# A change to a kernel

A Trainium2 kernel in Tile. Each change is traced through the code before it is run; then its result is given, and at the end why.

## The inputs

From the reference program:

~~~python
kernel_name = 'mk_adaln_ffn_d1_seqx_r2_54912a'
_drawn_inputs = setup_inputs
def setup_inputs(seed: int=0):
    np.random.seed(seed)
    _w = jnp.asarray
    def _rec_inputs():
        import jax
        import jax.numpy as jnp
        _rk = jax.random.key(seed)
        x = -7.109e-05 + 0.9999 * jax.random.normal(jax.random.fold_in(_rk, 1), (8, 512, 512), jnp.float32)
        _lenS = 512 - jax.random.randint(jax.random.fold_in(_rk, 7), (8,), 0, max(1, 512 // 4) + 1, jnp.int32)
        _lenS2 = 512 - jax.random.randint(jax.random.fold_in(_rk, 8), (8,), 0, max(1, 512 // 4) + 1, jnp.int32)
        cond_512 = 0.0061147 + 1.02565 * jax.random.normal(jax.random.fold_in(_rk, 11), (8, 256), jnp.float32)
        return (x, cond_512)
    x, cond_512 = _rec_inputs()
    def _L0_cond_setup():
        import jax, jax.numpy as jnp
        import numpy as np
        W_DIM = 256
        CLAMP = 256.0
        key = jax.random.key(seed)
        ks = jax.random.split(key, 6)
        B, L, C = (8, 4096, 512)
        return {'x': jax.random.normal(ks[0], (B, L, C), dtype=jnp.float32), 'w': jax.random.normal(ks[1], (B, W_DIM), dtype=jnp.float32), 'weight': jax.random.normal(ks[2], (C, C), dtype=jnp.float32), 'bias': jax.random.normal(ks[3], (C,), dtype=jnp.float32), 'affine_w': jax.random.normal(ks[4], (C, W_DIM), dtype=jnp.float32), 'affine_b': jnp.ones((C,), dtype=jnp.float32)}
    _L0_cond_all = _L0_cond_setup()
    _L0_cond_in = {k: v for k, v in _L0_cond_all.items() if k in ('weight', 'bias', 'affine_w', 'affine_b')}
    del _L0_cond_all
    def _L0_ffn_setup():
        import jax, jax.numpy as jnp
        import numpy as np
        from math import ceil
        CAPACITY_FACTOR = 2.0
        MIN_CAPACITY = 4
        key = jax.random.key(seed)
        ks = jax.random.split(key, 4)
        B, S, D, Di, E = (4, 1024, 512, 2048, 8)
        x = jax.random.normal(ks[0], (B, S, D), dtype=jnp.float32)
        Wr = jax.random.normal(ks[1], (D, E), dtype=jnp.float32) * D ** (-0.5)
        W1 = jax.random.normal(ks[2], (E, D, Di), dtype=jnp.float32) * D ** (-0.5)
        b1 = jnp.zeros((E, Di), dtype=jnp.float32)
        W2 = jax.random.normal(ks[3], (E, Di, D), dtype=jnp.float32) * Di ** (-0.5)
        b2 = jnp.zeros((E, D), dtype=jnp.float32)
        return {'x': x, 'Wr': Wr, 'W1': W1, 'b1': b1, 'W2': W2, 'b2': b2}
    _L0_ffn_all = _L0_ffn_setup()
    _L0_ffn_in = {k: v for k, v in _L0_ffn_all.items() if k in ('Wr', 'W1', 'b1', 'W2', 'b2')}
    del _L0_ffn_all
    return {'x': x, 'cond_512': cond_512, 'L0_cond_weight': _L0_cond_in['weight'], 'L0_cond_bias': _L0_cond_in['bias'], 'L0_cond_affine_w': _L0_cond_in['affine_w'], 'L0_cond_affine_b': _L0_cond_in['affine_b'], 'L0_ffn_Wr': _L0_ffn_in['Wr'], 'L0_ffn_W1': _L0_ffn_in['W1'], 'L0_ffn_b1': _L0_ffn_in['b1'], 'L0_ffn_W2': _L0_ffn_in['W2'], 'L0_ffn_b2': _L0_ffn_in['b2']}
def setup_inputs(seed=0):
    import zlib
    import numpy as np
    out = dict(_drawn_inputs(seed))
    spreads = {'L0_cond_affine_b': (1.0, 0.2), 'L0_ffn_b1': (0.0, 0.272), 'L0_ffn_b2': (0.0, 0.1)}
    factors = {}
    for name, (base, spread) in spreads.items():
        noise = np.random.default_rng([zlib.crc32(name.encode()), seed]).standard_normal(out[name].shape)
        drawn = base * np.exp(spread * noise) if base else spread * noise
        out[name] = jnp.asarray(drawn.astype(out[name].dtype))
    for name, factor in factors.items():
        out[name] = (out[name] * factor).astype(out[name].dtype)
    return out
~~~

## The kernel

This version passes the check below. Parts that the changes do not touch are left out, as marked.

~~~python
import math
from functools import partial
from contextlib import ExitStack
import concourse.bass as bass
import concourse.tile as tile
from concourse import mybir
from concourse._compat import with_exitstack
from concourse.bass_types import dram_disjoint_views
from concourse.masks import make_identity, make_upper_triangular
F32 = mybir.dt.float32
BF16 = mybir.dt.bfloat16
I32 = mybir.dt.int32
AF = mybir.ActivationFunctionType
ALU = mybir.AluOpType
AX = mybir.AxisListType
PSUM = bass.MemoryType.PSUM
DRAM = bass.MemoryType.DRAM
P = 128
CLAMP = 256.0
@with_exitstack
def tile_modulated_expert_choice_ffn(
    ctx: ExitStack,
# ... lines 23 to 29 left out
    wr: bass.AP,
    w1: bass.AP,
    b1T: bass.AP,
    w2: bass.AP,
    b2: bass.AP,
    out: bass.AP,
):
    nc = tc.nc
    B, L, C = x.shape
    W = condT.shape[0]
    E, D, H = w1.shape
    N = B * L
    K = max(4, math.ceil(N * 2.0 / E))
    NT = N // P
    LT = L // P
    CC, WC, DC, HC = C // P, W // P, D // P, H // P
    KG = K // P
    HALF = 512
    GH = HALF // P
    IDLE0, IDLE1, IDLE2 = 9, 8, 16
    GAIN = 1.0 / math.sqrt(W)
    SL = 32
    TB = 32
    LB = L // TB
    YW = D + E
    assert C == D == L == 512 and K == 1024
    out_rows = out.rearrange("b l d -> (b l) d")
    last_rows = dram_disjoint_views(out_rows, KG)
    const = ctx.enter_context(tc.tile_pool(name="const", bufs=1))
    dram = ctx.enter_context(tc.tile_pool(name="dram", bufs=1, space=DRAM))
    wpool = ctx.enter_context(tc.tile_pool(name="weights", bufs=1))
    ps_small = ctx.enter_context(tc.tile_pool(name="ps_small", bufs=1, space=PSUM))
    ps_t = ctx.enter_context(tc.tile_pool(name="ps_t", bufs=2, space=PSUM))
    ps_mm = ctx.enter_context(tc.tile_pool(name="ps_mm", bufs=1, space=PSUM))
    y_dram = dram.tile([N, YW], F32, name="y_dram")
    behind = {}
    def in_order(make, engine="PE"):
        if engine in behind:
            with tc.issue_after(behind[engine].ins):
                behind[engine] = make()
        else:
            behind[engine] = make()
        return behind[engine]
    def idle(n, ps):
        for _ in range(n):
            in_order(partial(nc.tensor.matmul, ps.rearrange("p (a k) -> p a k", k=P), ones,
                             ones.unsqueeze(1).to_broadcast([P, HALF // P, P]), start=True, stop=True))
    ones = const.tile([P, P], BF16, name="ones")
    nc.gpsimd.memset(ones, 1.0)
    idle(IDLE0, ps_mm.tile([P, HALF], F32, tag="c", name="ps_idle0", bufs=2))
    ident = const.tile([P, P], F32, name="ident")
    make_identity(nc, ident)
    upper = const.tile([P, P], BF16, name="upper")
    make_upper_triangular(nc, upper, val=1.0, diag=False)
    NL = P // E
    same = const.tile([P, P], BF16, name="same")
    ahead = const.tile([P, P], BF16, name="ahead")
    with tc.tile_pool(name="init", bufs=1) as init:
        pk = init.tile([P, P], I32, name="pk")
        nc.gpsimd.iota(pk, pattern=[[0, P]], base=0, channel_multiplier=1)
        pm = init.tile([P, P], I32, name="pm")
        nc.gpsimd.iota(pm, pattern=[[1, P]], base=0, channel_multiplier=0)
        ek = init.tile([P, P], I32, name="ek")
        nc.vector.tensor_scalar(ek, pk, E - 1, None, op0=ALU.bitwise_and)
        em = init.tile([P, P], I32, name="em")
# ... lines 95 to 98 left out
    iota_lo = const.tile([P, P], BF16, name="iota_lo")
    nc.gpsimd.iota(iota_lo, pattern=[[1, P]], base=0, channel_multiplier=0,
                   allow_small_or_imprecise_dtypes=True)
    iota_hi = const.tile([P, 2 * KG], BF16, name="iota_hi")
    nc.gpsimd.iota(iota_hi, pattern=[[1, 2 * KG]], base=0, channel_multiplier=0,
                   allow_small_or_imprecise_dtypes=True)
    iota_p = const.tile([P, 1], F32, name="iota_p")
    nc.gpsimd.iota(iota_p, pattern=[[0, 1]], base=0, channel_multiplier=1,
                   allow_small_or_imprecise_dtypes=True)
    iota_t = const.tile([P, NT], BF16, name="iota_t")
    nc.gpsimd.iota(iota_t, pattern=[[P, NT]], base=0, channel_multiplier=0,
                   allow_small_or_imprecise_dtypes=True)
    cont = const.tile([P, 2, P], F32, name="cont")
    nc.gpsimd.memset(cont, 1.0)
    nc.gpsimd.memset(cont[:, :, 0:1], 0.0)
    cont0 = const.tile([P, 2, NT + 1], F32, name="cont0")
    nc.gpsimd.memset(cont0, 1.0)
    nc.gpsimd.memset(cont0[:, :, 0:1], 0.0)
    TOP, RB = 6, 4
    NR = (30 - TOP) // RB
    LO, HI = P // 2, 2 * KG
    M = 1 << RB
    SG = P // M
    ST_G = NT // SG
    pk = const.tile([P, 1], I32, name="pk1")
    nc.gpsimd.iota(pk, pattern=[[0, 1]], base=0, channel_multiplier=1)
    two = const.tile([P, 4], I32, name="two")
    nc.gpsimd.iota(two, pattern=[[1, 4]], base=0, channel_multiplier=0)
    two_bits = const.tile([P, 15, 4], I32, name="two_bits")
    for n in range(15):
        last_digits = nc.vector.tensor_scalar(two_bits[:, n, :], two, 2 * (14 - n), None,
                                              op0=ALU.logical_shift_left)
    S = const.tile([P, NT, E], F32, name="S")
    S0 = const.tile([P, NT], F32, name="S0")
    b1_sb = const.tile([P, E, HC], F32, name="b1_sb")
    bias_sb = const.tile([P, CC], F32, name="bias_sb")
    idx = const.tile([P, E, KG], I32, name="idx")
    NP = 2
    HP = HC // NP
    U = HP // 2
    QD = D // 2
    Q = HALF // 2
    L2 = (1, 2, 7, 3, 4, 5, 6)
    ORDER = """
        1a1 h 1a6 2a1 1a2 h 1a7 1a5 2a6 2a2 w 6a1 1a3 2a7 2a5 1a4 6a6 6a2 5a1 2a3 6a7 6a5 2a4
# ... lines 144 to 149 left out
    def weight_blocks(kind, where, name):
        out = {}
        if kind == "w1":
            out["l2"] = wpool.tile([P, len(L2), 2, U * P], F32, tag="w1_l2", name=f"w1_l2_{name}")
        for (i, j), src in where.items():
            if kind == "w1":
                t = out["l2"][:, L2.index({(0, 0): 1, (1, 0): 2, (1, 1): 3, (0, 1): 7}[i, j]), :, :]
            else:
                t = wpool.tile([P, U, QD], F32, tag=f"{kind}_{i}{j}", name=f"{kind}_{i}{j}_{name}")
            if isinstance(src, list):
                for k in range(4):
                    nc.sync.dma_start(t[k * TB : (k + 1) * TB, :, :], src[k])
            else:
                nc.sync.dma_start(t, src)
            out[i, j] = t
        return out
    def weight_sum_steps(kind, blk, name):
        if kind == "w1":
            t1, t2, t4 = [blk["l2"][:, L2.index(which), :, :] for which in (5, 6, 4)]
        else:
            t1, t2, t4 = [wpool.tile([P, U, QD], F32, tag=f"w2_t{n}", name=f"w2_t{n}_{name}")
                          for n in (1, 2, 4)]
        blk["t1"], blk["t2"], blk["t3"], blk["t4"] = t1, t2, blk[0, 1], t4
        yield nc.vector.tensor_add(t1, blk[0, 0], blk[0, 1])
        yield nc.vector.tensor_add(t2, t1, blk[1, 1])
        yield nc.vector.tensor_add(t4, t2, blk[1, 0])
        yield nc.vector.tensor_add(blk[0, 1], blk[0, 1], blk[1, 1])
    def weight_sums(kind, blk, name):
        for _ in weight_sum_steps(kind, blk, name):
            pass
        if kind == "w1":
            b = {(k, j): blk["l2"][:, :, k, j * Q : (j + 1) * Q] for k in range(2) for j in range(2)}
            t = fx.tile([P, 3, len(L2), Q], F32, tag="w1_sums", name=f"w1_sums_{name}")
            t1, t2, t4 = [t[:, n, :, :] for n in range(3)]
            nc.vector.tensor_add(t1, b[0, 0], b[0, 1])
            nc.vector.tensor_add(t2, t1, b[1, 1])
            nc.vector.tensor_add(t4, t2, b[1, 0])
            nc.vector.tensor_add(b[0, 1], b[0, 1], b[1, 1])
            for m, which in enumerate(L2):
                all_ = {**b, "t1": t1, "t2": t2, "t3": b[0, 1], "t4": t4}
                blk["l2", which] = {n: v[:, m, :] for n, v in all_.items()}
    def load_w1(e, ps):
        where = {}
        for i in range(2):
            for j in range(2):
                h0 = ps * HP * P + j * U * P
                if e:
                    where[i, j] = w1[e, i * 2 * P : (i + 1) * 2 * P, h0 : h0 + U * P].rearrange(
                        "(k p) h -> p k h", p=P)
                else:
                    where[i, j] = [
                        w1[e, k * P + 2 * i * TB : k * P + 2 * (i + 1) * TB,
                           h0 : h0 + U * P].rearrange("(k a) h -> a k h", a=TB) for k in range(4)]
        w1_blocks[e, ps] = weight_blocks("w1", where, f"{e}_{ps}")
    def load_w2(e, ps):
        where = {}
        for i in range(2):
            for j in range(2):
                h0 = ps * HP * P + i * U * P
                where[i, j] = w2[e, h0 : h0 + U * P, j * QD : (j + 1) * QD].rearrange(
                    "(k p) d -> p k d", p=P)
        w2_blocks[e, ps] = weight_blocks("w2", where, f"{e}_{ps}")
    rt0 = ctx.enter_context(tc.tile_pool(name="rt0", bufs=1))
    rt2 = ctx.enter_context(tc.tile_pool(name="rt2", bufs=2))
    def route_first(p1c, reps, topc, last_top):
        R = ps_mm.tile([P, ST_G, P], F32, tag="b", name="ps_R")
        for r in range(ST_G):
            nc.tensor.transpose(R[:, r, :], reps[:, r, :, :].rearrange("p c g -> p (c g)"), ident)
        tot = ps_mm.tile([P, 1 << TOP], F32, tag="c", name="tot_top", bufs=2)
# ... lines 219 to 222 left out
        ok = p1c.tile([P, 1 << TOP], F32, name="ok_top")
        nc.vector.scalar_tensor_tensor(ok, tot, float(K), top.bitcast(F32),
                                       op0=ALU.is_ge, op1=ALU.mult)
        thr = rt2.tile([P, 1], F32, tag="thr0", name="thr_top")
        nc.vector.tensor_reduce(thr, ok, AX.X, ALU.max)
        for n in range(NR):
            cand = rt2.tile([P, 1], I32, tag="cand0", name=f"cand0_{n}")
            nc.vector.tensor_scalar(cand, owns[:, n : n + 1], thr[:, 0:1].bitcast(I32), None,
                                    op0=ALU.bitwise_or)
            mark = p1c.tile([P, ST_G, P], BF16, tag="mark0", name=f"mark0_{n}")
            cnt = rt2.tile([P, 1], F32, tag="cnt0", name=f"cnt0_{n}")
            nc.vector.tensor_scalar(mark, R, cand.bitcast(F32), None, op0=ALU.is_ge, op1=ALU.add,
                                    accum_out=cnt)
            ps = ps_small.tile([P, M], F32, tag="small", name=f"tot0_{n}")
            in_order(partial(nc.tensor.matmul, ps, cnt.to_broadcast([P, P]), of, start=True,
                             stop=True))
            if n > NR - 3:
                idle(4, ps_mm.tile([P, HALF], F32, tag="a", name=f"ps_idle_{n}", bufs=2))
            cands = rt2.tile([P, M], I32, tag="cands0", name=f"cands0_{n}")
            nc.vector.tensor_scalar(cands, digits[:, n, :], thr[:, 0:1].bitcast(I32), None,
                                    op0=ALU.bitwise_or)
            ok = rt2.tile([P, M], F32, tag="ok0", name=f"ok0_{n}")
            nc.vector.scalar_tensor_tensor(ok, ps, float(K), cands.bitcast(F32),
                                           op0=ALU.is_ge, op1=ALU.mult)
            thr = rt2.tile([P, 1], F32, tag="thr0", name=f"thr0_{n}")
            nc.vector.tensor_reduce(thr, ok, AX.X, ALU.max)
        marks = p1c.tile([P, 2, NT], BF16, name="marks0")
# ... lines 250 to 252 left out
        ps = ps_mm.tile([P, 2, 2, NT], F32, tag="a", name="rank0", bufs=2)
# ... lines 254 to 257 left out
        idle(IDLE1, ps_mm.tile([P, HALF], F32, tag="b", name="ps_idle1"))
        tot = p1c.tile([P, 2, NT + 1], F32, name="rtot0")
        nc.gpsimd.memset(tot[:, :, 0:1], 0.0)
        nc.vector.tensor_copy(tot[:, :, 1 : NT + 1], ps[:, 0, :, :])
        run = p1c.tile([P, 2, NT + 1], F32, name="run0")
# ... lines 263 to 266 left out
        need = p1c.tile([P, 1], F32, name="need0")
        nc.vector.tensor_scalar(need, run[:, 0, NT : NT + 1], -1.0, float(K), op0=ALU.mult, op1=ALU.add)
        r = p1c.tile([P, 2, NT], F32, name="r0")
        nc.vector.tensor_tensor(r, run[:, :, 0:NT], ps[:, 1, :, :], ALU.add)
        nc.vector.scalar_tensor_tensor(eq, r[:, 1, :], need[:, 0:1], eq, op0=ALU.is_lt, op1=ALU.mult)
        pos = p1c.tile([P, NT], F32, name="pos0")
# ... lines 273 to 276 left out
        pos_i = p1c.tile([P, NT], I32, name="pos0_i")
        nc.vector.tensor_scalar(pos_i, pos, -1.0, None, op0=ALU.add)
        part = p1c.tile([P, NT], I32, name="part0")
        nc.vector.tensor_scalar(part, pos_i, LO - 1, None, op0=ALU.bitwise_and)
        lo = rt0.tile([P, NT], BF16, name="lo0")
        nc.vector.tensor_copy(lo, part)
        part2 = p1c.tile([P, NT], I32, name="part20")
        nc.vector.tensor_scalar(part2, pos_i, LO.bit_length() - 1, None, op0=ALU.logical_shift_right)
        hi = rt0.tile([P, NT], BF16, name="hi0")
        nc.vector.tensor_copy(hi, part2)
        return lo, hi
    LH = L // 2
    with tc.tile_pool(name="p1c", bufs=1) as p1c, tc.tile_pool(name="p1", bufs=2) as p1, \
            tc.tile_pool(name="p1s", bufs=4) as p1s:
        aff_sb = p1.tile([P, CC, C], F32, tag="y", name="aff_sb", bufs=5)[:, 0:WC, :]
        nc.sync.dma_start(aff_sb, affT.rearrange("(k p) c -> p k c", p=P))
        cond_sb = p1c.tile([P, WC, B], F32, name="cond_sb")
        nc.sync.dma_start(cond_sb, condT.rearrange("(k p) b -> p k b", p=P))
        affb_in = p1c.tile([B, C], F32, name="affb_in")
        nc.scalar.dma_start(affb_in, affbT.rearrange("p n -> (p n)").partition_broadcast(B))
        nc.scalar.activation(cont0[:, 0, 0:1], cont0[:, 0, 0:1], AF.Sqrt)
        top = p1c.tile([P, 1 << TOP], I32, name="top")
        nc.gpsimd.iota(top, pattern=[[1, 1 << TOP]], base=0, channel_multiplier=0)
        nc.vector.tensor_scalar(top, top, 30 - TOP, None, op0=ALU.logical_shift_left)
        digit = p1c.tile([P, M], I32, name="digit")
        nc.gpsimd.iota(digit, pattern=[[1, M]], base=0, channel_multiplier=0)
        own = p1c.tile([P, 1], I32, name="own")
        nc.vector.tensor_scalar(own, pk[:, 0:1], SG.bit_length() - 1, None,
                                op0=ALU.logical_shift_right)
        digits = p1c.tile([P, NR, M], I32, name="digits")
        owns = p1c.tile([P, NR], I32, name="owns")
# ... lines 308 to 312 left out
        of = p1c.tile([P, M], F32, name="of")
        nc.vector.tensor_tensor(of, own.to_broadcast([P, M]), digit, ALU.is_equal)
        reps = p1c.tile([P, ST_G, M, SG], F32, name="reps")
        topc = p1c.tile([P, B, 1 << TOP], BF16, name="topc")
        x_tiles = {}
        def quarters(rows, i):
            return rows[:, i * P : (i + 1) * P].rearrange("(t a) c -> a t c", a=TB)
        def load_x(b):
            if b:
                t = p1.tile([P, LB, P], F32, tag="x", name=f"x_{b}", bufs=4)
                for i in range(4):
                    nc.sync.dma_start(t[i * TB : (i + 1) * TB, :, :], quarters(x[b], i))
            else:
                t = p1.tile([P, LT, C], F32, tag="x", name=f"x_{b}", bufs=4)
                rows = x[b].rearrange("(t p) c -> p t c", p=P)
                for h in range(2):
                    part = slice(h * LT // 2, (h + 1) * LT // 2)
                    nc.sync.dma_start(t[:, part, :], rows[:, part, :])
            x_tiles[b] = t
        load_x(0)
        wa_sb = p1.tile([P, CC, C], F32, tag="y", name="wa_sb", bufs=5)
        for j in range(CC):
            nc.sync.dma_start(wa_sb[:, j, :], weightT.rearrange("(m j) o -> m j o", j=CC)[:, j, :])
        nc.sync.dma_start(bias_sb, biasT)
        wr_in = p1c.tile([P, DC, E], F32, name="wr_in")
        nc.sync.dma_start(wr_in, wr.rearrange("(k p) e -> p k e", p=P))
        load_x(1)
        wt_sb = p1c.tile([P, CC, C], F32, name="wt_sb")
        for i in range(4):
            nc.sync.dma_start(wt_sb[i * TB : (i + 1) * TB, :, :],
                              weightT[i * P : (i + 1) * P, :].rearrange("(j a) o -> a j o", a=TB))
        nc.sync.dma_start(b1_sb.rearrange("p e h -> p (e h)"), b1T)
        load_x(2)
        load_x(3)
        def chunk(v, j):
            return v.rearrange("p (m j) -> p j m", j=CC)[:, j, :]
        def turn_x0(j):
            ps = ps_t.tile([P, L], F32, tag="t", name=f"ps_x{j}")
            for n in range(LT):
                in_order(partial(nc.tensor.transpose, ps[:, n * P : (n + 1) * P],
                                 chunk(x_tiles[0][:, n, :], j), ident))
            return ps
        wr_sb = p1c.tile([P, DC, SL], F32, name="wr_sb")
        nc.gpsimd.memset(wr_sb, 0.0)
        style_ps = ps_mm.tile([P, L], F32, tag="b", name="ps_style")[0:B, :]
        for k in range(WC):
            in_order(partial(nc.tensor.matmul, style_ps, cond_sb[:, k, :], aff_sb[:, k, :],
                             start=(k == 0), stop=(k == WC - 1)))
        style_rows = p1c.tile([B, 2, C], F32, name="style_rows")
# ... lines 362 to 368 left out
        styles = [p1c.tile([P, CC, B], F32, name=f"style{v}") for v in range(2)]
        def turn_style(v):
            ps = ps_small.tile([P, CC, B], F32, tag="small", name=f"ps_styleT{v}")
            for j in range(CC):
                row = style_rows[:, v, :]
                in_order(partial(nc.tensor.transpose, ps[:, j, :],
                                 row[:, j * P : (j + 1) * P] if v else chunk(row, j),
                                 ident[0:B, 0:B]))
            return in_order(partial(nc.vector.tensor_copy, styles[v], ps), "DVE")
        xmTs = {0: p1.tile([P, CC, L], F32, tag="xT", name="xmT_0")}
        turned = {j: turn_x0(j) for j in range(2)}
        turn_style(0)
        wt2 = p1.tile([P, CC, C], F32, tag="y", name="wt2", bufs=5)
        pss = [ps_mm.tile([P, L], F32, tag="c" if o > 1 else "a", name=f"ps_y0_{o}", bufs=2)
               for o in range(DC)]
        dcoef = p1c.tile([P, CC, B], F32, name="dcoef")
        def scale_x0(c):
            in_order(partial(nc.vector.tensor_scalar_mul, xmTs[0][:, c, :], turned[c],
                             styles[0][:, c, 0:1]), "DVE")
        def square(k):
            in_order(partial(nc.vector.tensor_mul, wt2[:, k, :], wa_sb[:, k, :], wa_sb[:, k, :]),
                     "DVE")
        def products(c):
            for o in range(DC):
                in_order(partial(nc.tensor.matmul, pss[o], wa_sb[:, c, o * P : (o + 1) * P],
                                 xmTs[0][:, c, :], start=(c == 0), stop=(c == CC - 1)))
        scale_x0(0)
        style2 = p1c.tile([P, CC, B], F32, name="style2")
# ... lines 397 to 409 left out
        ps = ps_mm.tile([P, L], F32, tag="b", name="ps_dcoef")
# ... lines 411 to 418 left out
        ps = ps_small.tile([P, CC, B], F32, tag="small", name="ps_dcoefT")
# ... lines 420 to 424 left out
        WB = {(k, j): wt_sb[:, 2 * k : 2 * k + 2, j * LH : (j + 1) * LH]
              for k in range(2) for j in range(2)}
        def projection_sums():
            for n in ("t1", "t2", "t4"):
                WB[n] = p1c.tile([P, 2, LH], F32, name=f"wt_{n}")
            nc.vector.tensor_sub(WB["t1"], WB[0, 1], WB[0, 0])
            nc.vector.tensor_sub(WB["t2"], WB[1, 1], WB["t1"])
            nc.vector.tensor_sub(WB["t4"], WB[1, 0], WB["t2"])
            WB["t3"] = WB[0, 1]
            return nc.vector.tensor_sub(WB["t3"], WB[1, 1], WB[0, 1])
        def turn_x(b):
            xmTs[b] = p1.tile([P, CC, L], F32, tag="xT", name=f"xmT_{b}")
# ... lines 437 to 443 left out
            if b % 2:
                two = [wpool.tile([P, U, QD], F32, tag=f"w2_t{n}", name=f"xs{n}_{b}") for n in (1, 2)]
            else:
                two = [wpool.tile([P, U, QD], F32, tag="w2_t4", name=f"xs1_{b}"),
                       p1.tile([P, U, QD], F32, tag="xs2", name=f"xs2_{b}", bufs=1)]
# ... lines 449 to 457 left out
        def score_products(b, yT, chunks, ps=None):
            if ps is None:
                ps = ps_t.tile([P, P], F32, tag="t", name=f"ps_lg{b}")
            for o in chunks:
                for t in range(LT):
                    in_order(partial(nc.tensor.matmul, ps[t * SL : (t + 1) * SL, :], wr_sb[:, o, :],
                                     yT[:, o, t * P : (t + 1) * P],
                                     start=(o == 0), stop=(o == DC - 1), skip_group_check=True))
            return ps
        def score_softmax(b, ps):
            lgT = p1s.tile([P, P], F32, tag="lgT", name=f"lgT_{b}", bufs=2)
            nc.scalar.copy(lgT, ps)
            lg4 = ps_small.tile([P, LT, SL], F32, tag="small", name=f"lg_{b}")
            in_order(partial(nc.tensor.transpose, lg4.rearrange("p t e -> p (t e)"), lgT, ident))
            lg = lg4[:, :, 0:E]
            mx = p1s.tile([P, LT], F32, tag="mx", name=f"mx_{b}")
            nc.vector.tensor_reduce(mx, lg, AX.X, ALU.max)
            ex = p1s.tile([P, LT, E], F32, tag="ex", name=f"ex_{b}")
            nc.vector.tensor_tensor(ex, lg, mx.unsqueeze(2).to_broadcast([P, LT, E]), ALU.subtract)
            nc.scalar.activation(ex, ex, AF.Exp)
            sm = p1s.tile([P, LT], F32, tag="sm", name=f"sm_{b}")
# ... lines 479 to 481 left out
            def scores():
                return nc.vector.tensor_tensor(S[:, here, :], ex,
                                               sm.unsqueeze(2).to_broadcast([P, LT, E]), ALU.mult)
            last = b == B - 1
            if not last:
                scores()
            nc.vector.tensor_mul(S0[:, here], ex[:, :, 0], sm)
            nc.vector.tensor_copy(reps[:, :, :, b],
                                  S0[:, here].unsqueeze(2).to_broadcast([P, ST_G, M]))
            ge = p1s.tile([P, 1 << TOP, LT], BF16, tag="getop", name=f"getop_{b}", bufs=2)
# ... lines 492 to 500 left out
        def store_scores(b):
            nc.gpsimd.dma_start(
                y_dram[b * L : (b + 1) * L, D:YW].rearrange("(t p) e -> p t e", p=P),
                S[:, b * LT : (b + 1) * LT, :])
        def clip(yT, o):
            y = yT[:, o, :]
            return nc.vector.tensor_scalar(y, y, CLAMP, -CLAMP, op0=ALU.min, op1=ALU.max)
        def rows_of_y(b, h, mark):
            if h == 0:
                ytoks[b] = p1.tile([P, LB, P], F32, tag="ytok", name=f"ytok_{b}", bufs=1)
            ytok = ytoks[b]
            for o in range(2 * h, 2 * h + 2):
                with tc.issue_after(mark.ins):
                    nc.vector.transpose(ytok[:, :, o * TB : (o + 1) * TB],
                                    yTs[b][:, o, :].rearrange("p (t b) -> p t b", b=TB))
            if h:
                for i in range(4):
                    nc.gpsimd.dma_start(quarters(y_dram[b * L : (b + 1) * L, :], i),
                                        ytok[i * TB : (i + 1) * TB, :, :])
        ytoks, yTs = {}, {}
        def unit(b, u, yT):
# ... lines 522 to 524 left out
            def bank(tag, bufs):
                return ps_mm.tile([P, L], F32, tag=tag, name=f"ps_y{tag}_{name}", bufs=bufs)[:, 0:LH]
            def mm(ps, left, right, start):
                for k in range(2):
                    in_order(partial(nc.tensor.matmul, ps, WB[right][:, k, u * P : (u + 1) * P],
                                     s[left][:, k, :], start=(start and k == 0), stop=(k == 1),
                                     skip_group_check=True))
            def part(i, j):
                o = 2 * j + u
                return (yT[:, o, i * LH : (i + 1) * LH], dcoef[:, o, b : b + 1],
                        bias_sb[:, o : o + 1])
            def snap(n, j):
                t = p1s.tile([P, LH], F32, tag=f"snap{n}", name=f"snap{n}_{name}", bufs=2)
                _, scale, bias = part(0, j)
                nc.scalar.activation(t, st["a"], AF.Identity, bias=bias, scale=scale)
                return t
            def add(i, j, ps, other):
                to, scale, _ = part(i, j)
                return nc.vector.scalar_tensor_tensor(to, ps, scale, other, op0=ALU.mult, op1=ALU.add)
            def p1_():
                st["a"] = bank("a", 2)
                mm(st["a"], (0, 0), (0, 0), True)
                st["s1"] = snap(1, 0)
            def p2_():
                st["b"] = bank("b", 1)
                mm(st["b"], (0, 1), (1, 0), True)
                add(0, 0, st["b"], st["s1"])
            def p6_():
                mm(st["a"], "s2", "t2", False)
                st["u2"] = snap(2, 0)
            def p7_():
                st["c"] = bank("c", 2)
                mm(st["c"], "s3", "t3", True)
            def p5_():
                mm(st["a"], "s1", "t1", False)
                st["u4"] = snap(4, 1)
                return add(1, 1, st["c"], st["u4"])
            def p4_():
                mm(st["c"], (1, 1), "t4", False)
                add(1, 0, st["c"], st["u2"])
                clip(yT, u)
            def p3_():
                mm(st["a"], "s4", (1, 1), False)
                to, scale, bias = part(0, 1)
                nc.scalar.activation(to, st["a"], AF.Identity, bias=bias, scale=scale)
                return clip(yT, u + 2)
            return [p1_, p2_, p6_, p7_, p5_, p4_, p3_]
        held = []
        summed = None
        for b in range(B):
# ... lines 575 to 578 left out
            if b == 6:
                load_w2(0, 0)
                steps = weight_sum_steps("w1", w1_blocks[0, 0], "0_0")
            yT = p1.tile([P, DC, L], F32, tag="y", name=f"yT_{b}", bufs=5)
            yTs[b] = yT
# ... lines 584 to 594 left out
            for u in range(2):
                with ExitStack() as held_back:
# ... lines 597 to 608 left out
                    if u == 0:
# ... lines 610 to 612 left out
                        lg = score_products(b - 1, yTs[b - 1], range(DC))
                    else:
                        score_softmax(b - 1, lg)
                        store_scores(b - 1)
# ... lines 617 to 629 left out
        for b, yT in late.items():
            ytok = p1.tile([P, LT, D], F32, tag="x", name=f"ytok_{b}", bufs=4)
            for t in range(LT):
                ps = ps_t.tile([P, D], F32, tag="t", name=f"ps_yt{b}_{t}")
# ... lines 634 to 636 left out
                nc.scalar.copy(ytok[:, t, :].rearrange("p (i o a) -> p i o a", i=4, a=TB),
                               ps.rearrange("p (o i a) -> p i o a", i=4, a=TB))
            nc.sync.dma_start(
                y_dram[b * L : (b + 1) * L, 0:D].rearrange("(t p) w -> p t w", p=P), ytok)
    rt = ctx.enter_context(tc.tile_pool(name="rt", bufs=1))
    def route_others():
        spare = gp.tile([P, GH * YW], F32, tag="xg", name="spare")
# ... lines 644 to 646 left out
        ps = ps_t.tile([P, 2, P], F32, tag="t", name="ps_ST")
# ... lines 648 to 651 left out
        def total(count, name):
            n = count.shape[-1]
            ps = ps_small.tile([P, n], F32, tag="small", name=f"tot_{name}")
            nc.tensor.matmul(ps, same, count, start=True, stop=True)
            return ps
        mark = run_
        cand = two_bits[:, 0, :]
        for n in range(15):
            cnt = rt2.tile([P, 3], BF16, tag="cnt", name=f"cnt_{n}")
# ... lines 661 to 664 left out
            ok = rt2.tile([P, 4], F32, tag="ok", name=f"ok_{n}")
# ... lines 666 to 668 left out
            thr = rt2.tile([P, 1], F32, tag="thr", name=f"thr_{n}")
            nc.vector.tensor_reduce(thr, ok, AX.X, ALU.max)
            if n < 14:
                cand = rt2.tile([P, 4], I32, tag="cand", name=f"cand_{n + 1}")
                nc.vector.tensor_scalar(cand, two_bits[:, n + 1, :], thr[:, 0:1].bitcast(I32), None,
                                        op0=ALU.bitwise_or)
        def ranks(mask, name):
# ... lines 676 to 680 left out
            ends = rt.tile([P, 3], BF16, tag="ends", name=f"ends_{name}")
            nc.vector.memset(ends[:, 0:1], 0.0)
            nc.vector.tensor_copy(ends[:, 1:3], run[:, :, P - 1])
            ps = ps_small.tile([P, 2], F32, tag="small", name=f"off_{name}")
# ... lines 685 to 687 left out
            off = rt.tile([P, 2], F32, tag="off", name=f"offs_{name}")
            nc.vector.tensor_copy(off, ps)
            return run, off
        cnt = rt2.tile([P, 1], BF16, tag="cnt", name="cnt_gt")
# ... lines 692 to 694 left out
        need = rt.tile([P, 1], F32, name="need")
        nc.vector.tensor_scalar(need, tot, -1.0, float(K), op0=ALU.mult, op1=ALU.add)
        r_eq, off = ranks(eq, "eq")
        room = rt.tile([P, 2], F32, name="room")
# ... lines 699 to 704 left out
        off1 = rt.tile([P, 2], F32, name="off1")
# ... lines 706 to 709 left out
        ps = ps_t.tile([P, 2, P], F32, tag="t", name="ps_pos")
# ... lines 711 to 717 left out
        lo = rt.tile([P, NT, E], BF16, name="lo")
        nc.vector.tensor_copy(lo, part)
        nc.vector.tensor_scalar(part, pos_i, 7, None, op0=ALU.logical_shift_right)
        hi = rt.tile([P, NT, E], BF16, name="hi")
# ... lines 722 to 724 left out
    def indices(e, room):
        lo, hi = places[e]
        oh = gp.tile([P, 2 * GH * YW], BF16, tag="xg", name=f"oh_{e}")[:, 0 : NT * P].rearrange(
# ... lines 728 to 745 left out
        ps = ps_small.tile([P, 2, KG], F32, tag="small", name=f"ps_idx{e}")
# ... lines 747 to 750 left out
        idx_f = rt2.tile([P, KG], F32, tag="idx_f", name=f"idx_f_{e}")
        nc.vector.tensor_reduce(idx_f, ps.rearrange("p a k -> p k a"), AX.X, ALU.add)
        nc.vector.tensor_copy(idx[:, e, :], idx_f)
    def first_indices():
        lo, hi = places[0]
        hot = gp.tile([P, 2 * GH * YW], BF16, tag="xg", name="hot_0")[:, 0 : NT * HI].rearrange(
# ... lines 757 to 759 left out
        both = gp.tile([P, 2 * GH * YW], BF16, tag="xg", name="oh_0")
# ... lines 761 to 766 left out
        ps = ps_small.tile([P, 2, KG], F32, tag="small", name="ps_idx0")
# ... lines 768 to 778 left out
        idle(IDLE2, ps_mm.tile([P, HALF], F32, tag="b", name="ps_idle2"))
        idx_f = rt2.tile([P, KG], F32, tag="idx_f", name="idx_f_0")
        nc.vector.tensor_reduce(idx_f, ps.rearrange("p a k -> p k a"), AX.X, ALU.add)
        nc.vector.tensor_copy(idx[:, 0, :], idx_f)
    fx = ctx.enter_context(tc.tile_pool(name="fx", bufs=1))
    gp = ctx.enter_context(tc.tile_pool(name="gp", bufs=2))
    sp = ctx.enter_context(tc.tile_pool(name="sp", bufs=2))
    op = ctx.enter_context(tc.tile_pool(name="op", bufs=2))
    gathered, sent = {}, {}
    gains = {}
    def gather(e):
        zs = [gp.tile([P, GH * YW], F32, tag="xg", name=f"xg_{e}_{i}") for i in range(2)]
        for i in range(2):
            rows = dram.tile([HALF, YW], F32, name=f"rows_{e}_{i}")
            z = zs[i][:, 0 : GH * D].rearrange("p (t c) -> p t c", c=P)
            for j in range(GH):
                g = i * GH + j
                to = zs[1][:, j * YW : (j + 1) * YW]
                nc.gpsimd.indirect_dma_start(
                    out=to, out_offset=None, in_=y_dram[:, :],
                    in_offset=bass.IndirectOffsetOnAxis(ap=idx[:, e, g : g + 1], axis=0),
                )
                nc.sync.dma_start(rows[j * P : (j + 1) * P, :], to)
            for q in range(4):
                nc.sync.dma_start(z[q * TB : (q + 1) * TB, :, :],
                                  rows[:, q * P : (q + 1) * P].rearrange("(t a) c -> a t c", a=TB))
            with nc.allow_non_contiguous_dma(reason="512 values"):
                nc.sync.dma_start(gains[e][:, i * GH : (i + 1) * GH],
                                  rows[:, D + e : D + e + 1].rearrange("(g p) o -> p (g o)", p=P))
            gathered[e, i] = z
    def left_sums(a11, a12, a21, a22, s):
        nc.vector.tensor_sub(s["s3"], a11, a21)
        nc.vector.tensor_sub(s["s1"], a22, a21)
        nc.vector.scalar_tensor_tensor(s["s2"], s["s3"], -1.0, a22, op0=ALU.mult, op1=ALU.subtract)
        return nc.vector.scalar_tensor_tensor(s["s4"], s["s2"], -1.0, a12, op0=ALU.mult,
                                              op1=ALU.subtract)
    tokens = {}
    def token_tiles(e):
        l2 = fx.tile([P, len(L2), 2, HALF], F32, tag="x_l2", name=f"x_l2_{e}")
        more = fx.tile([P, 3, len(L2), Q], F32, tag="x_sums", name=f"x_sums_{e}")
        base = {which: l2[:, m, :, :] for m, which in enumerate(L2)}
        xT = {(0, 0): base[1], (0, 1): base[2], (1, 1): base[4],
              (1, 0): more[:, 2, 0:4, :].rearrange("p (k i) t -> p k (i t)", k=2)}
        s = {"s1": base[5], "s2": base[6], "s3": base[7], "s4": base[3]}
        gain = gains.pop(e)
        ngain = fx.tile([P, KG], F32, tag="ngain", name=f"ngain_{e}")
        tokens[e] = ({**s, "11": xT[0, 0], "12": xT[0, 1], "22": xT[1, 1], "l2": l2, "more": more},
                     gain, ngain)
        return xT, s, gain, ngain
    def second_sums(e):
        s = tokens[e][0]
        a = {(i, k): s["l2"][:, :, k, i * Q : (i + 1) * Q] for i in range(2) for k in range(2)}
        s2 = {"s1": a[1, 0], **{f"s{n + 2}": s["more"][:, n, :, :] for n in range(3)}}
        left_sums(a[0, 0], a[0, 1], a[1, 0], a[1, 1], s2)
        for m, which in enumerate(L2):
            all_ = {**s2, "11": a[0, 0], "12": a[0, 1], "22": a[1, 1]}
            s["l2", which] = {n: v[:, m, :] for n, v in all_.items()}
    def prepare(e):
        xT, s, gain, ngain = token_tiles(e)
        for i in range(2):
            xg = gathered.pop((e, i))
            for k in range(2):
                nc.vector.transpose(
                    xT[i, k].rearrange("p j (t b) -> p t j b", b=TB),
                    xg[:, :, 2 * k * TB : 2 * (k + 1) * TB].rearrange("p t (j a) -> p t j a", a=TB))
        nc.vector.tensor_scalar_mul(ngain, gain, -1.0)
        left_sums(xT[0, 0], xT[0, 1], xT[1, 0], xT[1, 1], s)
    def first_tokens(started):
        half = [gp.tile([P, GH * YW], F32, tag="xg", name=f"xg_0_{i}").rearrange(
            "p (g w) -> p g w", w=YW) for i in range(2)]
        for j in range(GH):
            for i in range(2):
                g = i * GH + j
                last = nc.gpsimd.indirect_dma_start(
                    out=half[i][:, j, :], out_offset=None, in_=y_dram[:, :],
                    in_offset=bass.IndirectOffsetOnAxis(ap=idx[:, 0, g : g + 1], axis=0))
        with tc.issue_after(last.ins):
            nc.gpsimd.dma_start(
                out.rearrange("b l d -> b (l d)").rearrange("b (r w) -> (b r) w", r=16),
                x.rearrange("b l d -> b (l d)").rearrange("b (r w) -> (b r) w", r=16))
        xT, s, gain, ngain = token_tiles(0)
        for j in range(GH):
            cols = slice(j * P, (j + 1) * P)
            for i in range(2):
                ps = ps_t.tile([P, DC, P], F32, tag="t", name=f"ps_xg_{i}_{j}")
# ... lines 864 to 866 left out
                for k in range(2):
                    if i:
                        copied = nc.scalar.copy(xT[i, k][:, :, cols], ps[:, 2 * k : 2 * k + 2, :])
                    else:
                        nc.vector.tensor_copy(xT[i, k][:, :, cols], ps[:, 2 * k : 2 * k + 2, :])
            left_sums(*[xT[i, k][:, :, cols] for i in range(2) for k in range(2)],
# ... lines 873 to 879 left out
    def bank(tag, name, bufs):
        return ps_mm.tile([P, HALF], F32, tag=tag, name=f"ps_{tag}_{name}", bufs=bufs)
    def in_turns(units, between, keep=False, behind={}):
        held = []
# ... lines 884 to 905 left out
    def product(ps, lefts, rights, start):
        n = len(lefts)
        for k in range(n):
            nc.tensor.matmul(ps, lefts[k], rights[k], start=(start and k == 0), stop=(k == n - 1),
                             skip_group_check=True)
    def second_level(e, p, which, r, H, third):
        s, blk = tokens[e][0]["l2", which], w1_blocks[e, p]["l2", which]
        name = f"{e}_{p}_{which}{r}"
        if which in (1, 5, 6):
            lie = [sp.tile([P, HALF], F32, tag={1: "snap1", 5: "snap4", 6: "snap2"}[which],
# ... lines 916 to 922 left out
        def mm(tag, left, right, start):
            if start:
                if tag == "a" and third:
                    t = bank("a", f"qa{name}", 2)
                elif tag == "a":
                    t = ps_t.tile([P, HALF], F32, tag="t", name=f"ps_qa{name}")
                else:
                    t = bank(tag, f"q{tag}{name}", 1 if tag == "b" else 2)
                st[tag] = t[:, 0:Q]
            product(st[tag], [blk[right][:, r * P : (r + 1) * P]], [s[left]], start)
        def snap(n, scale=1.0):
            t = sp.tile([P, Q], F32, tag=f"osnap{n}", name=f"q{n}_{name}")
            nc.scalar.mul(t, st["a"], scale)
            return t
        def p1():
            mm("a", "11", (0, 0), True)
            st["s1"] = snap(1)
        def p2():
            mm("b", "12", (1, 0), True)
            return nc.vector.tensor_add(out[0, 0], st["b"], st["s1"])
        def p6():
            mm("a", "s2", "t2", False)
            st["u2"] = snap(2)
        def p7():
            mm("c", "s3", "t3", True)
        def p5():
            mm("a", "s1", "t1", False)
            nc.vector.tensor_sub(out[1, 1], snap(4, -1.0), st["c"])
        def p3():
            mm("a", "s4", (1, 1), False)
            nc.scalar.mul(out[0, 1], st["a"], -1.0)
        def p4():
            mm("c", "22", "t4", False)
            nc.vector.tensor_add(out[1, 0], st["c"], st["u2"])
# ... lines 957 to 960 left out
        held = list(held)
# ... lines 962 to 984 left out
        st, there = {}, set()
        def output(i, j, n, scale=1.0):
            nc.vector.tensor_add(out[i, j], out[i, j], st[n])
            nc.scalar.activation(out[i, j], out[i, j], AF.Gelu, bias=bias[j], scale=scale)
# ... lines 989 to 991 left out
            def can(name, *needs):
                if name in there or not all(n in there for n in needs):
                    return False
                there.add(name)
                return True
# ... lines 997 to 1011 left out
    def hidden_unit(e, p, u, H, early=False):
        blk = w1_blocks[e, p]
# ... lines 1014 to 1017 left out
        def mm(ps, left, right, start):
            s = tokens[e][0]
            product(ps, [blk[right][:, k, u * P : (u + 1) * P] for k in range(2)],
                    [s[left][:, k, :] for k in range(2)], start)
        def second_product():
            st["b"] = bank("b", name, 1)
            mm(st["b"], "12", (1, 0), True)
            return p2()
        def begin(cols):
            s = tokens[e][0]
            for to, left, right in (("a", "11", (0, 0)), ("b", "12", (1, 0))):
                if to not in st:
                    st[to] = bank("c" if u and to == "b" else to, f"{name}_{to}", 1 if to == "b" and not u else 2)
                for k in range(2):
                    in_order(partial(nc.tensor.matmul, st[to][:, cols],
                                     blk[right][:, k, u * P : (u + 1) * P], s[left][:, k, cols],
                                     start=(cols.start == k == 0), stop=(k == 1),
                                     skip_group_check=True))
        def snap(n):
            t = sp.tile([P, HALF], F32, tag=f"snap{n}", name=f"snap{n}_{name}",
                        bufs=2)
            nc.scalar.copy(t, st["a"])
            return t
        def p1():
            if not early:
                st["a"] = bank("a", name, 2)
                mm(st["a"], "11", (0, 0), True)
            st["s1"] = snap(1)
        def p2():
            added = nc.vector.tensor_add(st["b"], st["b"], st["s1"])
            nc.scalar.activation(out[0, 0], st["b"], AF.Gelu, bias=bias[0])
            return added
        def p6():
            mm(st["a"], "s2", "t2", False)
            st["u2"] = snap(2)
        def p7():
            st["c"] = bank("c", name, 2)
            mm(st["c"], "s3", "t3", True)
        def p5():
            mm(st["a"], "s1", "t1", False)
            st["u4"] = snap(4)
            nc.vector.tensor_add(st["u4"], st["u4"], st["c"])
            nc.scalar.activation(out[1, 1], st["u4"], AF.Gelu, bias=bias[1], scale=-1.0)
        def p3():
            mm(st["a"], "s4", (1, 1), False)
            nc.scalar.activation(out[0, 1], st["a"], AF.Gelu, bias=bias[1], scale=-1.0)
        def p4():
            mm(st["c"], "22", "t4", False)
            nc.vector.tensor_add(st["c"], st["c"], st["u2"])
            nc.scalar.activation(out[1, 0], st["c"], AF.Gelu, bias=bias[0])
# ... lines 1068 to 1073 left out
    def out_unit(e, p, v, H, b2_sb):
        _, gain, ngain = tokens[e]
        blk = w2_blocks[e, p]
# ... lines 1077 to 1079 left out
        s = {n: sp.tile([P, HALF], F32, tag=f"snap{t}", name=f"h{n}_{name}").rearrange(
# ... lines 1081 to 1085 left out
        G = [(gain[:, g : g + 1], ngain[:, g : g + 1]) for g in (v, v + GH)]
        o = [op.tile([P, D], F32, tag=f"o{i}", name=f"o{i}_{name}") for i in range(2)]
        st = {}
        def mm(ps, left, right, start):
            product(ps, [s[left][:, k, :] for k in range(U)],
                    [blk[right][:, k, :] for k in range(U)], start)
        def snap(n, scale):
            t = sp.tile([P, QD], F32, tag=f"osnap{n}", name=f"snap{n}_{name}")
            nc.scalar.mul(t, st["a"], scale)
            return t
        def p1():
            st["a"] = bank("a", name, 2)[:, 0:QD]
            mm(st["a"], "11", (0, 0), True)
            st["s1"] = snap(1, G[0][0])
        def p2():
            b = bank("b", name, 1)[:, 0:QD]
            mm(b, "12", (1, 0), True)
            return nc.vector.scalar_tensor_tensor(o[0][:, 0:QD], b, G[0][0], st["s1"],
                                                  op0=ALU.mult, op1=ALU.add)
        def p6():
            mm(st["a"], "s2", "t2", False)
            st["u2"] = snap(2, G[1][0])
        def p7():
            st["c"] = bank("c", name, 2)[:, 0:QD]
            mm(st["c"], "s3", "t3", True)
        def p5():
            mm(st["a"], "s1", "t1", False)
            st["u4"] = snap(4, G[1][1])
            nc.vector.scalar_tensor_tensor(o[1][:, QD:D], st["c"], G[1][1], st["u4"],
                                           op0=ALU.mult, op1=ALU.add)
        def send(i):
            if p == 0:
                nc.vector.scalar_tensor_tensor(o[i], b2_sb, G[i][0], o[i],
                                               op0=ALU.mult, op1=ALU.add)
            g = i * GH + v
            sent["last"] = nc.gpsimd.indirect_dma_start(
                out=last_rows[g] if e == E - 1 else out_rows,
                out_offset=bass.IndirectOffsetOnAxis(ap=idx[:, e, g : g + 1], axis=0),
                in_=o[i][:, :], in_offset=None, compute_op=ALU.add,
            )
        def p3():
            mm(st["a"], "s4", (1, 1), False)
            nc.scalar.mul(o[0][:, QD:D], st["a"], G[0][1])
            send(0)
        def p4():
            mm(st["c"], "22", "t4", False)
            nc.vector.scalar_tensor_tensor(o[1][:, 0:QD], st["c"], G[1][0], st["u2"],
                                           op0=ALU.mult, op1=ALU.add)
            send(1)
        def last_p7():
            p7()
            nc.vector.scalar_tensor_tensor(o[1][:, 0:QD], st["c"], G[1][0], st["u2"],
                                           op0=ALU.mult, op1=ALU.add)
        def last_p4():
            b = bank("b", name + "_p4", 1)[:, 0:QD]
            mm(b, "22", "t4", True)
            nc.vector.scalar_tensor_tensor(o[1][:, 0:QD], b, G[1][0], o[1][:, 0:QD],
                                           op0=ALU.mult, op1=ALU.add)
            send(1)
# ... lines 1145 to 1147 left out
    def fetch(e):
        gains[e] = fx.tile([P, KG], F32, tag="gain", name=f"gain_{e}", bufs=2)
        with tc.issue_after(sent["last"].ins):
            gather(e)
    def sums(kind, blocks, key):
        if key in blocks:
            weight_sums(kind, blocks[key], f"{key[0]}_{key[1]}")
    first_indices()
    gains[0] = fx.tile([P, KG], F32, tag="gain", name="gain_0", bufs=2)
    H = fx.tile([P, U, 2, KG * P], F32, tag="H", name="H_0_0")
    early = [hidden_unit(0, 0, u, H, early=True) for u in range(2)]
    first_tokens([begin for begin, _ in early])
    for e in range(E):
        room = gp.tile([P, GH * YW], F32, tag="xg", name=f"b2_{e}")
        b2_sb = room[:, 0:D]
        nc.sync.dma_start(b2_sb, b2[e, :].partition_broadcast(P))
        for p in range(NP):
            nxt = (e, p + 1) if p + 1 < NP else (e + 1, 0)
            if e or p:
                H = fx.tile([P, U, 2, KG * P], F32, tag="H", name=f"H_{e}_{p}")
# ... lines 1168 to 1190 left out
def kernel(**inputs):
# ... lines 1192 to 1194 left out
    def get(name):
        return np.asarray(inputs[name])
    def columns(a):
        return np.ascontiguousarray(a.reshape(-1, P).T)
# ... lines 1199 to 1213 left out
    for name, a in given.items():
        a = np.ascontiguousarray(a)
        arrays[f"in_{name}"] = a
        args.append(nc.dram_tensor(f"in_{name}", a.shape, mybir.dt.from_np(a.dtype),
                                   kind="ExternalInput").ap())
    args.append(nc.dram_tensor("out_0", given["x"].shape, F32, kind="ExternalOutput").ap())
# ... lines 1220 to 1224 left out
~~~

## The check

Each version is built for the chip and then run in the instruction-level simulator with its race detector on. The run must end, and the outputs must be finite and agree with the reference within bounds. A version can fail by a data race, a semaphore race, a deadlock, NaN or inf, wrong values, a read of memory that it has not written, or a refusal by the build. The simulator fills memory that was never written with NaN and refuses most reads of bytes that still belong to an earlier tile. Tile gives a tile its slot at its first write; tiles of one tag take their slots in the order in which the code first writes them, while other ready work may be reordered; a deadlock over slots is found when the kernel is built.

## Change 1, to the kernel above

~~~diff
--- before.py
+++ after.py
@@ -162,18 +162,30 @@
             else:
                 nc.sync.dma_start(t, src)
             out[i, j] = t
+        if name != "0_0" and not any(isinstance(src, list) for src in where.values()):
+            if kind == "w1":
+                out["t1"] = out["l2"][:, L2.index(5), :, :]
+            else:
+                out["t1"] = wpool.tile([P, U, QD], F32, tag="w2_t1", name=f"w2_t1_{name}")
+            nc.sync.dma_start(out["t1"], where[0, 0])
+            nc.gpsimd.dma_start(out=out["t1"], in_=where[0, 1], accum_op=ALU.add)
+            nc.gpsimd.dma_start(out=out[0, 1], in_=where[1, 1], accum_op=ALU.add)
         return out
     def weight_sum_steps(kind, blk, name):
         if kind == "w1":
             t1, t2, t4 = [blk["l2"][:, L2.index(which), :, :] for which in (5, 6, 4)]
         else:
-            t1, t2, t4 = [wpool.tile([P, U, QD], F32, tag=f"w2_t{n}", name=f"w2_t{n}_{name}")
+            t1, t2, t4 = [blk["t1"] if n == 1 and "t1" in blk else
+                          wpool.tile([P, U, QD], F32, tag=f"w2_t{n}", name=f"w2_t{n}_{name}")
                           for n in (1, 2, 4)]
+        there = "t1" in blk
         blk["t1"], blk["t2"], blk["t3"], blk["t4"] = t1, t2, blk[0, 1], t4
-        yield nc.vector.tensor_add(t1, blk[0, 0], blk[0, 1])
+        if not there:
+            yield nc.vector.tensor_add(t1, blk[0, 0], blk[0, 1])
         yield nc.vector.tensor_add(t2, t1, blk[1, 1])
         yield nc.vector.tensor_add(t4, t2, blk[1, 0])
-        yield nc.vector.tensor_add(blk[0, 1], blk[0, 1], blk[1, 1])
+        if not there:
+            yield nc.vector.tensor_add(blk[0, 1], blk[0, 1], blk[1, 1])
     def weight_sums(kind, blk, name):
         for _ in weight_sum_steps(kind, blk, name):
             pass
~~~

### Trace

1. Hunk by hunk.
- `weight_blocks`: for a name other than `"0_0"` with no list source, `out["t1"]` becomes `l2[:, L2.index(5)]` (w1) or a new `wpool` tile of tag `w2_t1`. One sync DMA fills it from `where[0, 0]`. One gpsimd DMA adds `where[0, 1]` to it, and another adds `where[1, 1]` to `out[0, 1]`.
- `weight_sum_steps`: w2 takes t1 from `blk` when it is there; `there` is read before `blk["t1"]` is assigned; the first and fourth additions are skipped when `there`.
- No PSUM bank and no hand-written semaphore is touched.

2. Which blocks take the new path? HC = 2048/128 = 16, NP = 2, HP = 8, U = 4. `load_w1(0, ps)` uses lists for every source, so w1 0_0 and 0_1 keep the old path. w2 0_0 is excluded by name. The new path covers w2 0_1, and both kinds from 1_0 to 7_1. The generator `steps = weight_sum_steps("w1", w1_blocks[0, 0], "0_0")` therefore still has four yields, so a count of `next()` on it in the left-out lines cannot change. The other visible consumer, `for _ in weight_sum_steps(...)`, does not care about the count.

3. Shapes. For w1, `out["l2"]` is [128, 7, 2, 512], so slot L2.index(5) = 5 is [128, 2, 512]. `where[0, 0]` is 256 rows by 512 columns seen as "p k h": [128, 2, 512]. For w2, t1 is [128, 4, 256], and the source is 512 rows by 256 columns as "p k d": [128, 4, 256]. They match. The other six l2 slots are 1 for (0,0), 2 for (1,0), 3 for (1,1), 7 for (0,1), and 6 and 4 for the sums; 5 collides with none.

4. Are the new operands legal? The accumulating DMAs come from `nc.gpsimd`; the Trainium skill's DMA page allows per-element accumulation only on the software path, which is that queue. Source DRAM and destination SBUF are both F32, so no cast. The same page gives a compute-unit limit of 2048 elements; the contiguous source runs here are 512 (w1) and 256 (w2). Each destination names an element once, partitions come from dim 0, and later dims remain in the row. The kernel already accumulates through `compute_op=ALU.add` on an indirect DMA; `accum_op` is the spelling on the plain one, which no printed line confirms.

5. Values. Old: t1 = W00 + W01, t2 = t1 + W11, t4 = t2 + W10, then t3 = W01 + W11 in place. New: t1 is loaded with W00, then gets W01 from DRAM, not from `out[0, 1]`. So is t1 spoiled if the second accumulation turns `out[0, 1]` into W01 + W11 first? No: `in_=where[0, 1]` reads `w1`/`w2` in DRAM, which nothing writes. t2 reads t1 and `blk[1, 1]`, which keeps W11; t4 reads t2 and `blk[1, 0]`. With the fourth addition skipped, W11 is added to `blk[0, 1]` once. For e=1, p=0 and for e=7, p=1 the same chain holds with other offsets h0 (0 and 1024).

6. Does the second level of w1 see the sums? `weight_sums` forms `b` over all seven slots after the generator is exhausted. Slot 5 holds t1, slot 7 holds W01 + W11, slots 6 and 4 the DVE sums. Its in-place `tensor_add(b[0, 1], b[0, 1], b[1, 1])` writes columns of every slot, after the accumulations in code order, so Tile's access history orders it behind them.

7. Ordering of a plain write and the accumulation on the same bytes. The skill warns that nothing holds bytes between an accumulate's read and write, and that two DMAs are unordered even on one engine; the full completion semaphore is the order. The sync `dma_start(out["t1"], where[0, 0])` and the gpsimd accumulation overlap as writes, so Tile records a write-after-write edge across processors and emits the wait. The same edge joins the load of `out[0, 1]`, made in the loop, to its accumulation. The DVE reads of t1 follow the accumulation by a read-after-write edge. For `t3`, the matmuls read `blk[0, 1]` in `p7` after the gpsimd write by the same tracking. For w1, all seven slots are slices of one tile, whose edges are by overlap or coarser. That closes the race question.

8. Slot order of `w2_t1`, bufs=1. Before, the tile for 0_1 was first written in the sums; now at the load. Could the load precede the last use of the 0_0 t1? The existing tiles `w2_00`…`w2_11` also have one buffer, and are first written in the same call just before. If an out_unit of the old block still read `blk[1, 1]` (p3) later in the code, the load of `w2_11` would already have had to wait for it in the old version. In a unit p5, which uses t1, is defined ahead of p3 in the sequence the other units print (p5, then p3 or p4); the unit order list itself is left out. The sums of the old block are written ahead of those products. So the t1 of the old block has its last reader before the load under that order. The exact call place in the main loop is left out.

9. The other users of tag `w2_t1` are `xs1_b` for odd b, last b = 7, in phase 1. The 0_1 load needs `w2_00` free, hence the use of w2 0_0 by the first out_units, which need tokens gathered after phase 1. Those xs tiles are done by then; 0_0's own t1 keeps its old first write in the sums. No reversed order arises.

10. Does the gpsimd queue now block itself? An accumulation waits for its sync load, which waits for the release of the old slot by PE. PE may have to wait for a PSUM bank whose reader needs an `o` slot (bufs=2), released by `send` on gpsimd. Those sends belong to products written before the load, so they precede the accumulation in code order, and the scheduler emits an instruction only with its slot and sources available. `fetch` puts the gather behind `sent["last"]`, an earlier instruction on the same queue; that edge points backward only. No cycle shows.

11. Could the added gpsimd writes hit bytes of `idx`, `o` or `out`? Their destinations are weight tiles only. Output scatter order is untouched: `out_rows` accumulations keep their own edges, and `last_rows` is unaffected. SBUF grows by nothing: slot 5 and tag `w2_t1` already exist with the same size.

12. Unwritten reads: `out["t1"]` is fully written by the sync DMA before being accumulated into, and `out[0, 1]` by the loop. No NaN enters.

13. Weighing. No fault follows from the printed lines. The riskiest access is the gpsimd accumulation onto `out["t1"]` right after the sync load; it is closed by Tile's write-after-write edge on the same tile. Residual doubt lies in the unseen place of `load_w2` against the old t1's last reader. The forecast is a pass.

Verdict before the run: it passes the check (chance of passing: 80 in 100).

### Result

The version passed the check. It also gave the right result on a Trainium2 chip.

## Why change 1 passed

A near version deadlocked:

~~~text
DeadlockException: Deadlock detected!
Tile xs1_7_1001 (needed by I-1003, InstTensorTensor from kernel.py::463) is waiting for a slot of tag 'w2_t1' of pool 'weights' (bufs=1); all of that tag's slots are held by w2_t1_0_0_958.
Tile w1_l2_0_1_2111 (needed by I-2112, InstDMACopy from kernel.py::161) is waiting for a slot of tag 'w1_l2' of pool 'weights' (bufs=1); all of that tag's slots are held by w1_l2_0_0_704.
Tile w2_00_0_1_2390 (needed by I-2391, InstDMACopy from kernel.py::163) is waiting for a slot of tag 'w2_00' of pool 'weights' (bufs=1); all of that tag's slots are held by w2_00_0_0_950.
[cut]
~~~

From that version to this one:

~~~diff
--- before.py
+++ after.py
@@ -163,5 +163,5 @@
                 nc.sync.dma_start(t, src)
             out[i, j] = t
-        if not any(isinstance(src, list) for src in where.values()):
+        if name != "0_0" and not any(isinstance(src, list) for src in where.values()):
             if kind == "w1":
                 out["t1"] = out["l2"][:, L2.index(5), :, :]
@@ -176,7 +176,7 @@
             t1, t2, t4 = [blk["l2"][:, L2.index(which), :, :] for which in (5, 6, 4)]
         else:
-            t2, t4 = [wpool.tile([P, U, QD], F32, tag=f"w2_t{n}", name=f"w2_t{n}_{name}")
-                      for n in (2, 4)]
-            t1 = blk["t1"]
+            t1, t2, t4 = [blk["t1"] if n == 1 and "t1" in blk else
+                          wpool.tile([P, U, QD], F32, tag=f"w2_t{n}", name=f"w2_t{n}_{name}")
+                          for n in (1, 2, 4)]
         there = "t1" in blk
         blk["t1"], blk["t2"], blk["t3"], blk["t4"] = t1, t2, blk[0, 1], t4
~~~

The delicate place is tag `w2_t1` of pool `weights`, which has one slot. The first phase takes that slot for `xs1_{b}` at every odd `b`, the last being `b` = 7. `if b == 6:` calls `load_w2(0, 0)` before that.

The guard `name != "0_0"` keeps this early load from writing a t1 tile. For that block, `weight_sum_steps` still allocates t1 itself through `blk["t1"] if n == 1 and "t1" in blk else wpool.tile(...)`.

The near version lacked the guard and took `t1 = blk["t1"]`. Its load therefore first wrote `w2_t1_0_0_958` ahead of `xs1_7_1001`, and the message says exactly that: `xs1_7_1001`, needed by I-1003, waits while `w2_t1_0_0_958` holds the only slot.

That slot is freed only after the first expert's out products read t1. Those need the gathered rows, which need routing, and routing needs the scores of batch 7: a cycle. The rows on `w1_l2_0_1_2111` and `w2_00_0_1_2390` are likely downstream of it, since those loads wait for expert 0's blocks.

The deciding rule is the check's statement that tiles of one tag are first written in code order and take a slot at first write. Later blocks keep the new path; the build's pass shows their loads cause no cycle. The near version gave no program.

The trace in hindsight. Step 9 decided it: it named `xs1_b` up to b = 7 as the other user of the tag and noted that 0_0's t1 "keeps its old first write in the sums". It did not trace that `load_w2(0, 0)` runs at `b == 6`, ahead of `xs1_7`, so it never said what the guard prevents.

Steps 8 and 10 rested on the left-out main loop for the place of later loads and sends. Step 4 left the `accum_op` spelling open. The passing build settles the slot order and the spelling, and the chip run gave the right values.

To carry over. When a change moves a tile's first write from its computation to an early load, list every other user of that tag that is first written between the two places, and check that the early tile's last reader does not depend on them.
